# A change to a kernel

A Trainium2 kernel in raw Bass. Each change is traced through the code before it is run; then its result is given, and at the end why.

## The inputs

From the reference program:

~~~python
kernel_name = 'mk_conv_preact_d4_conv_nhwc256_r4_b1da8f'
~~~

The reference program's inputs, by name, type and shape:

~~~text
x: float32 [2, 64, 64, 64]
L0_conv_gcn_weight: float32 [256, 256]
L0_conv_gcn_bias: float32 [256]
L0_conv_gcn_qw: float32 [64, 256]
L0_conv_gcn_qb: float32 [64]
L0_conv_gcn_kw: float32 [64, 256]
L0_conv_gcn_kb: float32 [64]
L0_conv_gcn_vw: float32 [256, 256]
L0_conv_gcn_vb: float32 [256]
L0_conv_qw: float32 [64, 256]
L0_conv_qb: float32 [64]
L0_conv_kw: float32 [64, 256]
L0_conv_kb: float32 [64]
L0_conv_vw: float32 [256, 256]
L0_conv_vb: float32 [256]
L1_conv_W_in: float32 [256, 64]
L1_conv_W_conv: float32 [128, 1, 4]
L1_conv_b_conv: float32 [128]
L1_conv_W_xproj: float32 [36, 128]
L1_conv_W_dt: float32 [128, 4]
L1_conv_b_dt: float32 [128]
L1_conv_A_log: float32 [128, 16]
L1_conv_D_param: float32 [128]
L1_conv_W_out: float32 [64, 128]
L1_conv_gamma: float32 [64]
L1_conv_beta: float32 [64]
L2_conv_t_norm_w: float32 [2, 64]
L2_conv_t_Win: float32 [2, 64, 296]
L2_conv_t_Wconv: float32 [2, 160, 4]
L2_conv_t_bconv: float32 [2, 160]
L2_conv_t_dt_bias: float32 [2, 8]
L2_conv_t_A_log: float32 [2, 8]
L2_conv_t_D: float32 [2, 8]
L2_conv_t_gn_w: float32 [2, 128]
L2_conv_t_Wout: float32 [2, 128, 64]
L2_conv_b_norm_w: float32 [2, 64]
L2_conv_b_Win: float32 [2, 64, 296]
L2_conv_b_Wconv: float32 [2, 160, 4]
L2_conv_b_bconv: float32 [2, 160]
L2_conv_b_dt_bias: float32 [2, 8]
L2_conv_b_A_log: float32 [2, 8]
L2_conv_b_D: float32 [2, 8]
L2_conv_b_gn_w: float32 [2, 128]
L2_conv_b_Wout: float32 [2, 128, 64]
L3_conv_t_norm_w: float32 [2, 64]
L3_conv_t_Win: float32 [2, 64, 296]
L3_conv_t_Wconv: float32 [2, 160, 4]
L3_conv_t_bconv: float32 [2, 160]
L3_conv_t_dt_bias: float32 [2, 8]
L3_conv_t_A_log: float32 [2, 8]
L3_conv_t_D: float32 [2, 8]
L3_conv_t_gn_w: float32 [2, 128]
L3_conv_t_Wout: float32 [2, 128, 64]
L3_conv_b_norm_w: float32 [2, 64]
L3_conv_b_Win: float32 [2, 64, 296]
L3_conv_b_Wconv: float32 [2, 160, 4]
L3_conv_b_bconv: float32 [2, 160]
L3_conv_b_dt_bias: float32 [2, 8]
L3_conv_b_A_log: float32 [2, 8]
L3_conv_b_D: float32 [2, 8]
L3_conv_b_gn_w: float32 [2, 128]
L3_conv_b_Wout: float32 [2, 128, 64]
~~~

## The kernel

This version passes the check below. Parts that the changes do not touch are left out, as marked.

~~~python
from contextlib import ExitStack
import concourse.bass as bass
from concourse import mybir
F32 = mybir.dt.float32
BF16 = mybir.dt.bfloat16
ALU = mybir.AluOpType
ACT = mybir.ActivationFunctionType
AX = mybir.AxisListType
NB, L, CH = 2, 64, 64
P = NB * CH
TOK = L * L
BANK = 512
NCHUNK = TOK // BANK
NGROUP = L // 8
NH, HP, NS = 8, 16, 16
PADL = L + 3
# ... lines 17 to 20 left out
WORK = 6400
LAST1 = S1 + 2
# ... lines 23 to 29 stand in the diff
             ("nw", 1), ("gnw", 2), ("wo0", 128), ("wo1", 128)]
L0_COLS = [("gq", 128), ("gk", 128), ("gv", 512), ("gw", 512), ("gb", 2), ("gqb", 1), ("gkb", 1), ("gvb", 2),
           ("q", 128), ("qb", 1), ("k", 128), ("kb", 1), ("v", 512), ("vb", 256)]
L1_COLS = [("winx_a", 128), ("winx_b", 128), ("wca", 128), ("wcb", 128), ("wz", 128), ("wxp", 128), ("wdt", 128), ("bconv", 1),
           ("bdt", 1), ("alog", 16), ("dp", 1), ("wout", 64), ("gamma", 1), ("beta", 1)]
def width(cols):
    return sum(n for _, n in cols)
def spans(cols):
    at, out = 0, {}
# ... lines 39 to 42 left out
def program(nc, x, consts, pool_sel, state_sel, l0w, l1w, callw, out):
    ctx = ExitStack()
    with ctx:
# ... lines 46 to 48 left out
        def sg(name):
            if name not in sems:
                sems[name] = ctx.enter_context(nc.semaphore(name))
            return sems[name]
        class Order:
            def __init__(self, eng, name, base=0):
                self.eng, self.name, self.base, self.n = eng, name, base, 0
            def __call__(self, ins):
                self.n += 1
                ins.then_inc(sg(self.name), 1)
                self.eng.wait_ge(sg(self.name), self.base + self.n)
        bank = [ctx.enter_context(nc.psum_tensor(f"bank{i}", [128, BANK], F32))[:, :] for i in range(8)]
        X = sb("X", TOK)
        Y = sb("Y", TOK)
        XP = sb("XP", 1 + L * PADL + 7)
        XN = XP[:, 0:TOK]
        Z2 = sb("Z2", 2 * TOK)
        O = sb("O", TOK)
        SS = sb("SS", TOK)
        SQ = sb("SQ", TOK)
# ... lines 69 to 75 left out
        def C(name, parts=128):
            a, b = Cs[name]
            return cst[0:parts, a:b]
        ident = C("ident")
        XN3, O3, Y3 = (t.rearrange("p (i j) -> p i j", j=L) for t in (XN, O, Y))
        Z24 = Z2.rearrange("p (h i j) -> p h i j", h=2, j=L)
        XP3 = XP[:, 1:1 + L * PADL].rearrange("p (q l) -> p q l", l=PADL)
        def group_of(t3, direction, g):
            if direction == 0:
                return t3[:, :, 8 * g:8 * g + 8].rearrange("p i j -> p j i")
            return t3[:, 8 * g:8 * g + 8, :]
        def grid(t):
            return t.rearrange("p (q l) -> p q l", l=L)
        def xn_group(g):
            return XP3[:, 8 * g:8 * g + 8, 3:3 + L]
        cols_dram = nc.dram_tensor("decay_cols_kept", (2, 3, 128, 512), BF16, kind="Internal").ap()
        squares = [O[:, BANK * h:BANK * h + BANK] for h in range(2)]
# ... lines 93 to 96 left out
        XS = [[work[:, 2048 + SEQS * (2 * i + b):2048 + SEQS * (2 * i + b + 1)] for b in range(2)] for i in range(2)]
        BB = work[:, 4192:5216]
        LHS = [work[:, 5216 + 512 * i:5728 + 512 * i].bitcast(BF16) for i in range(2)]
        RHS = [SS[:, 2048 * i:2048 * i + 2048].bitcast(BF16) for i in range(2)]
        SPLIT = {name: [extra[:, 256 * (3 * i + j):256 * (3 * i + j) + 256].bitcast(BF16) for j in range(3)]
                 for i, name in enumerate("FEPQ")}
        C2 = extra[:, 3072:3584]
        TX, TBC = SQ[:, 0:512], SQ[:, 512:1024]
# ... lines 105 to 114 stand in the diff
        Dhalf = FW[:, 768:1280]
        bias_x = FW[:, 1280:1536].bitcast(BF16)
# ... lines 117 to 119 left out
        expA, hbbc = small[:, 16:17], small[:, 56:57]
# ... lines 121 to 147 left out
                        call(m, n, d, m * 4 + n * 2 + d)
                mod_post(m)
# ... lines 150 to 156 stand in the diff
                front(s, 0)
            for t in range(-2, NK1 * S1 + 5):
# ... lines 159 to 161 left out
        def y_value(m, n, d):
            return m * 5 + n * 2 + d + 1
        @block.sync
        def _(sp):
            sp.dma_start(cst, consts).then_inc(sg("constants_loaded"), 16)
            for b in range(NB):
                sp.dma_start(Otok[:, :, b, :], x_tok[b].rearrange("(t p) c -> p t c", p=128)).then_inc(
                    sg("x_loaded"), 16)
            sp.dma_start(w0, l0w).then_inc(sg("stage0_weights_loaded"), 16)
            sp.dma_start(poolS, pool_sel).then_inc(sg("stage0_weights_loaded"), 16)
            sp.dma_start(w1, l1w).then_inc(sg("stage1_weights_loaded"), 16)
            sp.dma_start(stateS, state_sel).then_inc(sg("stage1_weights_loaded"), 16)
            for d in range(2):
                sp.dma_start(raws[d], callw[d]).then_inc(sg(f"block_weights_loaded{d}"), 16)
            def call(m, n, d, c):
                def rows_of_x(g):
                    sp.wait_ge(sg("normed"), c * 8 + g + 1)
                    if g >= 2:
                        sp.wait_ge(sg("x_projected"), c * 16 + 2 * (g - 1))
                        sp.wait_ge(sg("bc_projected"), c * 8 + g - 1)
                    a = SEQS * g
                    for b in range(NB):
                        own, dst = XP[64 * b:64 * b + 64, :], XS[g % 2][b]
                        sp.dma_start(dst[0:64, :], own[:, a + 1:a + 1 + SEQS]).then_inc(sg(f"x_rows{g % 2}"), 16)
                        sp.dma_start(dst[64:128, :], own[:, a:a + SEQS]).then_inc(sg(f"x_rows{g % 2}"), 16)
                def rows_of_decay(g):
# ... lines 188 to 213 stand in the diff
                    rows_of_x(g)
                    rows_of_decay(g)
                if c + 2 < 8:
                    sp.wait_ge(sg(f"block_done{d}"), m * 2 + n + 1)
                    sp.dma_start(raws[d], callw[c + 2]).then_inc(sg(f"block_weights_loaded{d}"), 16)
            rounds(sp, lambda m: None, call, lambda m: None)
            for b in range(NB):
                sp.wait_ge(sg("out_turned"), 8)
                sp.dma_start(out_tok[b].rearrange("(t p) c -> p t c", p=128), Otok[:, :, b, :]).then_inc(
                    sg("output_stored"), 16)
            sp.wait_ge(sg("output_stored"), 32)
# ... lines 225 to 229 left out
        def _(pe):
            mm, tr = nc.tensor.matmul, nc.tensor.transpose
            def groupnorm(g):
                pe.wait_ge(sg("gn_sum"), g + 1)
                mm(bank[7][:, 0:1], C("pair"), small[:, 0:1], start=True, stop=True).then_inc(sg("gn_mean"), 1)
                pe.wait_ge(sg("gn_square"), g + 1)
                mm(bank[7][:, 8:9], C("pair"), small[:, 2:3], start=True, stop=True).then_inc(sg("gn_var"), 1)
# ... lines 237 to 321 left out
            def stage1():
# ... lines 323 to 325 left out
                def front(s, f):
# ... lines 327 to 340 left out
                    if s == 8:
                        pe.wait_ge(sg("s1_xd"), f + 1)
                        pe.wait_ge(sg("s1_z"), f + 1)
                        mm(bank[1], W1("wdt")[96:128, :], xd[96:128, :], start=True, stop=True,
                           tile_position=(96, 0)).then_inc(sg("s1_dtp"), 1)
                def slot(t):
# ... lines 347 to 364 left out
                    if 0 <= ta < NK1 * S1:
# ... lines 366 to 368 left out
                        mm(bank[7], ident, hc[ta % 4], start=(ta % S1 == 0), stop=(ta % S1 == S1 - 1),
                           skip_group_check=True).then_inc(sg("s1_acc"), 1)
# ... lines 371 to 381 left out
                for ch in range(NCHUNK):
                    pe.wait_ge(sg("ln_square"), ch + 1)
                    mm(bank[ch], C("mean64"), SQ[:, BANK * ch:BANK * ch + BANK], start=True,
                       stop=True).then_inc(sg("ln_var"), 1)
            def call(m, n, d, c):
                raw = raws[d]
# ... lines 388 to 420 stand in the diff
                        if k >= 1:
                            pe.wait_ge(sg("x_ready"), c * 16 + k)
                        mm(bank[3], ones_b[0:32, :], bias_x[0:32, :], start=True, stop=False, skip_group_check=True)
                    for j in (2 * half, 2 * half + 1):
# ... lines 425 to 432 left out
                def project_bc(g):
# ... lines 434 to 436 left out
                    for t, at in ((0, 3), (1, 1)):
                        for j in range(4):
                            src = XS[g % 2][j % 2].rearrange("p (q l) -> p q l", l=PADL)[:, :, at:at + L]
                            last = mm(bank[6][32 * j:32 * j + 32, :], wbc[t][:, 32 * j:32 * j + 32], src,
                                      start=(t == 0), stop=(t == 1), tile_position=(0, 32 * j),
                                      skip_group_check=True)
                    last.then_inc(sg("bc_projected"), 1)
                def scores(g):
# ... lines 445 to 449 left out
                def decay_logs(u):
# ... lines 451 to 454 left out
                    if u % 8 == 0:
                        pe.wait_ge(sg(f"decay_cols{r}"), (c * 4 + u // 16 + 1) * 96)
# ... lines 457 to 459 left out
                    mm(bank[2], rows[32:64, :], cols[32:64, :, :], start=True, stop=True,
                       tile_position=(32, 0)).then_inc(sg("decay_logs2"), 1)
                    if u >= 2:
                        pe.wait_ge(sg("decay_least"), c * L + u - 1)
                    mm(bank[u % 2], rows[0:32, :], cols[0:32, :, :], start=True, stop=True,
                       tile_position=(0, 0)).then_inc(sg("decay_logs1"), 1)
                def y(u):
# ... lines 467 to 472 stand in the diff
                    xs = X2[k % 2][:, 256 * j:256 * j + 256]
                    for hd in range(2):
                        for by, first_ in ((Dhalf, True), (MM[u % 2], False)):
                            for h4 in range(4):
                                h = 4 * hd + h4
                                a = 256 * hd + 64 * j
                                last = mm(bank[4 + k % 2][32 * h4:32 * h4 + 32, a:a + 64],
                                          xs[:, 32 * h:32 * h + 32], by[:, 64 * h:64 * h + 64],
                                          start=first_, stop=not first_, tile_position=(0, 32 * h4),
# ... lines 482 to 493 stand in the diff
                        last = mm(bank[7], wog[hd], Z2[:, TOK * hd + BANK * g:TOK * hd + BANK * g + BANK],
                                  start=(hd == 0), stop=(hd == 1))
                    last.then_inc(sg("out_psum"), 1)
                for tau in range(FIRST, LAST):
                    if 0 <= tau - 1 < L:
# ... lines 499 to 509 stand in the diff
            turn_in()
            groupnorm(0)
# ... lines 512 to 517 left out
        def _(act):
            A = nc.scalar.activation
            def groupnorm(g):
                act.wait_ge(sg("gn_centre"), g + 1)
                A(SQ, X, ACT.Square, bias=small[:, 1:2], accum_out=small[:, 2:3]).then_inc(sg("gn_square"), 1)
                act.wait_ge(sg("gn_var"), g + 1)
                A(small[:, 3:4], bank[7][:, 8:9], ACT.Ln, bias=C("eps5")).then_inc(sg("gn_log"), 1)
                act.wait_ge(sg("gn_log"), g + 1)
                A(small[:, 4:5], small[:, 3:4], ACT.Exp, scale=-0.5).then_inc(sg("gn_scale"), 1)
            def softplus_exp(prefix, v, e, r, base):
# ... lines 528 to 530 left out
                A(e, e, ACT.Exp, scale=-1.0).then_inc(sg(prefix + "_e"), 1)
                act.wait_ge(sg(prefix + "_e"), base + 1)
                A(r, e, ACT.Ln, bias=C("two")).then_inc(sg(prefix + "_log"), 1)
                act.wait_ge(sg(prefix + "_log"), base + 1)
                A(r, r, ACT.Exp, scale=-1.0).then_inc(sg(prefix + "_exp"), 1)
# ... lines 536 to 597 left out
            def slot(t_):
                k, s = t_ // S1, t_ % S1
                te = t_ + 2
                if te < NK1 * S1:
# ... lines 602 to 609 left out
                    A(dA[te % 2][:, :, 1:L], dt1[(te // S1) % 2].rearrange("p (s l) -> p s l", l=L)[:, :, 1:L],
                      ACT.Exp, scale=negA[:, te % S1:te % S1 + 1]).then_inc(sg("s1_dA"), 1)
                if next_front(t_) is not None:
                    front(s, next_front(t_))
                if k >= 1 and s == 4:
                    act.wait_ge(sg("s1_out"), k)
                    A(O3[:, :, (k - 1) * J1:k * J1].rearrange("p i j -> p j i"),
                      bank[1][:, 0:256].rearrange("p (j i) -> p j i", i=L), ACT.Copy).then_inc(sg("s1_stored"), 1)
# ... lines 618 to 620 left out
            chunks = [slice(BANK * ch, BANK * ch + BANK) for ch in range(NCHUNK)]
            for ch, at in enumerate(chunks):
                act.wait_ge(sg("ln_centred"), ch + 1)
                A(SQ[:, at], O[:, at], ACT.Square).then_inc(sg("ln_square"), 1)
            for ch, at in enumerate(chunks):
                act.wait_ge(sg("ln_var"), ch + 1)
                A(SS[:, at], bank[ch], ACT.Ln, bias=C("eps5")).then_inc(sg("ln_log"), 1)
                act.wait_ge(sg("ln_log"), ch + 1)
                A(SS[:, at], SS[:, at], ACT.Exp, scale=-0.5).then_inc(sg("ln_scale"), 1)
            def call(m, n, d, c):
                raw = raws[d]
                def W(name):
                    a, b = Ws[name]
                    return raw[:, a:b]
                nc.scalar.preload_act_table_set(LN_EXP)
# ... lines 636 to 671 stand in the diff
                        if k >= 1:
                            act.wait_ge(sg("x_ready"), c * 16 + k)
                        A(TX, bank[3], ACT.Tanh, scale=0.5).then_inc(sg("x_tanh"), 1)
                    g = every(tau, 8, -7, NGROUP)
                    if g is not None:
# ... lines 677 to 679 left out
                        A(TBC, bank[6], ACT.Tanh, bias=hbbc, scale=0.5).then_inc(sg("bc_tanh"), 1)
                        act.wait_ge(sg("bc_tanh"), c * 8 + g + 1)
                        A(bank[6], bank[6], ACT.Identity, bias=W("bbc")).then_inc(sg("bc_biased"), 1)
                    g = every(tau, 8, 10, NGROUP)
                    if g is not None:
                        act.wait_ge(sg("gated"), c * 16 + 2 * g + 2)
                        if g >= 1:
                            act.wait_ge(sg("squares_psum"), c * 8 + g)
# ... lines 688 to 694 stand in the diff
                        act.wait_ge(sg("gate_log"), c * 8 + g + 1)
                        A(gate, gate, ACT.Exp, scale=-0.5).then_inc(sg("gate_scale"), 1)
            rounds(act, lambda m: groupnorm(m + 2), call, lambda m: None)
            for k in range(1, 8, 2):
                act.wait_ge(sg("out_in_psum"), k + 1)
                A(O[:, BANK * k:BANK * k + BANK], bank[k], ACT.Copy).then_inc(sg("out_turned"), 1)
        @block.gpsimd
        def _(pool):
# ... lines 703 to 715 left out
            g.tensor_copy(ones_b[0:32, :], C("ones")[0:32, :])
# ... lines 717 to 720 left out
            for r in range(2):
                for h in range(8):
                    last = g.tensor_copy(RHS[r][0:64, 512 * h:512 * h + 512].rearrange("p (u l) -> p u l", l=L),
                                         C("dec_rhs")[0:64, L * h:L * h + L].unsqueeze(1).broadcast_to([64, 8, L]))
# ... lines 725 to 739 stand in the diff
                    pool.wait_ge(sg("decay_ready"), c * L + u + 1)
                    if u >= 2:
                        pool.wait_ge(sg("y_psum"), c * L + u - 1)
                    g.tensor_tensor(MM[u % 2].rearrange("p (h l) -> p h l", l=L),
                                    DK[u % 3].rearrange("p (h l) -> p h l", l=L),
# ... lines 745 to 748 left out
        def _(dve):
            v = nc.vector
            for k in range(0, 8, 2):
                dve.wait_ge(sg("in_turned"), k + 1)
                v.tensor_copy(X[:, BANK * k:BANK * k + BANK], bank[k]).then_inc(sg("x_placed"), 1)
            dve.wait_ge(sg("x_placed"), 8)
            def groupnorm(g, dst, ready):
                v.tensor_reduce(small[:, 0:1], X, AX.X, ALU.add).then_inc(sg("gn_sum"), 1)
# ... lines 757 to 759 left out
                v.tensor_scalar(dst, X, small[:, 1:2], small[:, 4:5], ALU.add, ALU.mult).then_inc(sg(ready), 1)
# ... lines 761 to 866 left out
            def softplus(k, x, e, r, y, order):
                if k == 0:
                    order(v.tensor_tensor(r, r, e, ALU.mult))
                elif k == 1:
                    order(v.tensor_tensor(y, r, r, ALU.mult))
                elif k == 2:
                    order(v.tensor_scalar(e, y, LOG1P[4], None, ALU.mult))
                elif k < 6:
                    order(v.scalar_tensor_tensor(e, e, LOG1P[6 - k], y, ALU.add, ALU.mult))
                elif k == 6:
                    order(v.scalar_tensor_tensor(e, e, LOG1P[0], r, ALU.add, ALU.mult))
                else:
                    order(v.scalar_tensor_tensor(x, x, 0.0, e, ALU.max, ALU.add))
# ... lines 880 to 948 left out
            chunks = [slice(BANK * ch, BANK * ch + BANK) for ch in range(NCHUNK)]
            for ch, at in enumerate(chunks):
                dve.wait_ge(sg("ln_mean"), ch + 1)
                v.tensor_tensor(O[:, at], O[:, at], bank[ch], ALU.subtract).then_inc(sg("ln_centred"), 1)
            dve.wait_ge(sg("ln_centred"), NCHUNK)
            order = Order(dve, "ln_order")
            for ch, at in enumerate(chunks):
                dve.wait_ge(sg("ln_scale"), ch + 1)
                order(v.scalar_tensor_tensor(O[:, at], O[:, at], W1("gamma"), SS[:, at], ALU.mult, ALU.mult))
                order(v.scalar_tensor_tensor(X[:, at], O[:, at], W1("beta"), X[:, at], ALU.add, ALU.add))
            v.memset(small[:, 59:60], 0.0).then_inc(sg("ln_done"), 1)
            def call(m, n, d, c):
                raw = raws[d]
# ... lines 962 to 973 stand in the diff
                order = Order(dve, "fold_order", c * 5)
                bx, third = W("bx")[0:32, :], [C("thirds")[0:32, j:j + 1] for j in range(3)]
                order(v.tensor_copy(bias_hi[0:32, :], bx))
                order(v.tensor_tensor(bias_rest[0:32, :], bx, bias_hi[0:32, :], ALU.subtract))
                order(v.tensor_copy(bias_mid[0:32, :], bias_rest[0:32, :]))
                order(v.tensor_tensor(bias_rest[0:32, :], bias_rest[0:32, :], bias_mid[0:32, :], ALU.subtract))
# ... lines 980 to 982 left out
                    sg("bias_parts"), 1)
# ... lines 984 to 1043 stand in the diff
                        dve.wait_ge(sg("y_psum"), c * L + 4 * (k - 1))
                    for b in range(NB):
# ... lines 1046 to 1051 left out
                def gate_b(g):
# ... lines 1053 to 1060 left out
                def gate_c(g):
                    v.scalar_tensor_tensor(C2[0:64, :], TBC[64:128, :], 1.0, bank[6][64:128, :], ALU.add,
                                           ALU.mult).then_inc(sg("bc_ready"), 1)
                def scale_scores(g):
# ... lines 1065 to 1067 left out
                    v.tensor_tensor(grid(GM[g % 2]), grid(bank[6]), C("diag2").unsqueeze(1).broadcast_to([128, 8, L]),
                                    ALU.mult).then_inc(sg("gm_ready"), 1)
                def gate_y(k):
                    dve.wait_ge(sg("y_psum"), c * L + 4 * k + 4)
# ... lines 1072 to 1077 stand in the diff
                    v.tensor_tensor(grown, bank[7], gate, ALU.mult).then_inc(sg("scaled"), 1)
                    dve.wait_ge(sg("scaled"), c * 8 + g + 1)
                    yq = group_of(Y3, d, g)
                    v.tensor_tensor(yq, yq, grid(grown), ALU.add).then_inc(sg("grown"), 1)
                for tau in range(FIRST, LAST):
                    u = tau + 2
                    if 0 <= u < L:
                        dve.wait_ge(sg("decay_logs1"), c * L + u + 1)
                        dve.wait_ge(sg("d2_copied"), c * L + u + 1)
# ... lines 1087 to 1097 stand in the diff
                dve.wait_ge(sg("grown"), c * NGROUP + NGROUP)
                v.tensor_copy(small[:, 62:63], small[:, 60:61]).then_inc(sg("y_ready"), 1)
                dve.wait_ge(sg("y_ready"), y_value(m, n, d) + 1)
# ... lines 1101 to 1103 left out
            def leave(m):
                v.tensor_tensor(X, X, Y, ALU.add).then_inc(sg("x_added"), 1)
# ... lines 1106 to 1109 left out
            for k in range(0, 8, 2):
                dve.wait_ge(sg("out_in_psum"), k + 1)
                v.tensor_copy(O[:, BANK * k:BANK * k + BANK], bank[k]).then_inc(sg("out_turned"), 1)
def _constants():
# ... lines 1114 to 1130 left out
    for k, sign in ((0, 1.0), (32, -1.0)):
        for j in range(3):
            for h in range(8):
                rhs[k + 6 + 8 * j + h] = col // 64 == h
# ... lines 1135 to 1140 stand in the diff
    c["mask16"] = np.where((p[:, None] // 8) == k16[None, :], 0.0, -1e30)
    c["maskbc"] = np.where(b[:, None] == k16[None, :], 0.0, -1e30)
    c["ones"] = np.ones((128, 128))
    c["eps6"], c["eps6x4"], c["eps5"] = (np.full((128, 1), e) for e in (1e-6, 4e-6, 1e-5))
    pos = np.linspace(0.0, 15.0, 64).astype(f)
    lo = (5 * l) // 21
# ... lines 1147 to 1168 left out
def _pack(cols, given):
    import numpy as np
    out = np.zeros((128, width(cols)), np.float32)
    at = spans(cols)
    for name, a in given.items():
        lo, hi = at[name]
# ... lines 1175 to 1191 left out
def _stage1(w):
# ... lines 1193 to 1201 left out
    for at in (0, 32, 64):
# ... lines 1203 to 1205 left out
    wdt = np.zeros((128, 128), np.float32)
# ... lines 1207 to 1212 left out
def _block(norm_w, Win, Wconv, bconv, dt_bias, A_log, D, gn_w, Wout):
# ... lines 1214 to 1232 left out
    for hd in range(2):
        wz = np.zeros((2, 64, 4, 2, 16), np.float32)
# ... lines 1235 to 1239 left out
    wdt = np.zeros((2, 64, 48), np.float32)
    for b in range(2):
        wdt[b, :, 16 + 8 * b:24 + 8 * b] = Win[:, 288:296]
    g["wdt"], g["bdt"] = wdt.reshape(128, 48), np.tile(dt_bias, 16)
# ... lines 1244 to 1269 left out
~~~

## The check

Each version is built for the chip and then run in the instruction-level simulator with its race detector on. The run must end, and the outputs must be finite and agree with the reference within bounds. A version can fail by a data race, a semaphore race, a deadlock, NaN or inf, wrong values, a read of memory that it has not written, or a refusal by the build. The simulator fills memory that was never written with NaN and refuses most reads of bytes that still belong to an earlier tile. The race detector takes semaphore waits and drains, with what follows from them, as order. Queue order serves between TensorE's matmuls and transposes, except in the row-tile case below; on another engine it does not order a compute instruction's write after an earlier compute instruction's read, whatever the distance. It also counts as data races, when nothing orders them, two engines on one PSUM bank and 32-partition quadrant, reads included; two matmuls from different row tiles of one tiling mode into one bank and quadrant; and two Pool instructions in which different Q7 cores both read or both write the same 16 partitions, the cores being counted from each operand's start partition. A wait on an engine's compute instruction covers its earlier compute instructions. Most reads of SBUF or PSUM bytes last written under another tensor's name are refused, padding included.

## Change 1, to the kernel above

~~~diff
--- before.py
+++ after.py
@@ -23,7 +23,7 @@
 LN_EXP = "natural_log_exp_and_others"
 LOG1P = (2.00000000788, 0.666663159351, 0.400248537234, 0.279614188352, 0.281746572615)
 CONST_COLS = [("ident", 128), ("mean64", 128), ("pair", 128), ("ssum", 128), ("diag2", 64), ("stack", 64),
-              ("restart", 512), ("dec_rhs", 512), ("dec_lhs", 128), ("thirds", 3), ("two", 1), ("mask16", 16), ("maskbc", 16), ("ones", 128), ("eps6", 1), ("eps6x4", 1), ("eps5", 1),
+              ("restart", 512), ("dec_rhs", 512), ("dec_lhs", 128), ("thirds", 3), ("mean2", 32), ("widen", 128), ("two", 1), ("mask16", 16), ("maskbc", 16), ("ones", 128), ("eps6", 1), ("eps6x4", 1), ("eps5", 1),
               ("interp", 512), ("wy", 64)]
 CALL_COLS = [("wx", 128), ("cxa", 128), ("cxb", 128), ("wbc", 128), ("cbca", 128), ("cbcb", 128),
              ("bx", 128), ("bbc", 1), ("wz0", 128), ("wz1", 128), ("wdt", 48), ("bdt", 1), ("alog", 1), ("dh", 8),
@@ -105,10 +105,17 @@
         GM = [SQ[:, 1024 + 512 * i:1536 + 512 * i] for i in range(2)]
         MM = [SQ[:, 2048 + 512 * i:2560 + 512 * i] for i in range(2)]
         DK = [SQ[:, 3072:3584], SQ[:, 3584:4096], O[:, 3072:3584]]
-        tz = [SQ[:, 512 * i:512 * i + 512] for i in range(4)]
+        scale2 = [O[:, 512 * i:512 * i + 512] for i in range(2)]
+        wide = [2, 3, 4, 5, 6, 7, 0, 1]
         DT, dte, dtr, dty = (O[:, 512 * i:512 * i + 512] for i in range(4))
         dA_, dF, dE, dL = (O[:, 2048 + 512 * i:2560 + 512 * i] for i in range(4))
         dP, dQ, rest_v, rest_p = (SQ[:, 2048 + 512 * i:2560 + 512 * i] for i in range(4))
+        rest_e = SQ[:, 1536:2048]
+        tz = [dte, dtr, dty]
+        def z_place(i):
+            return (i % 3, (4, 5, 7)[i % 3]) if i < 8 else (2, 7)
+        Z_SLOTS = {-8: (3, 4), -7: (5, 6), -6: (7,), -5: (8,), -3: (9,), -1: (10,), 1: (11,), 3: (12,), 5: (13,),
+                   7: (14,), 9: (15,)}
         wxa, wxb = FW[:, 0:128], FW[:, 128:256]
         wbc = [FW[:, 256 + 128 * t:384 + 128 * t] for t in range(2)]
         wog = [FW[:, 512 + 128 * h:640 + 128 * h] for h in range(2)]
@@ -150,7 +157,7 @@
         def every(tau, period, offset, count):
             i, r = divmod(tau - offset, period)
             return i if r == 0 and 0 <= i < count else None
-        LAST, FIRST = L + 15, -9
+        LAST, FIRST = L + 16, -9
         RH, RC = 4, 4
         def slots_of_states(slot, front):
             for s in range(S1):
@@ -188,26 +195,30 @@
                     if g >= 2:
                         sp.wait_ge(sg("decay_logs1"), c * L + 8 * (g - 1))
                         sp.wait_ge(sg("decay_logs2"), c * L + 8 * (g - 1))
-                    for k, name in enumerate("PQ"):
+                    for k, (name, ready) in enumerate((("P", "split_P"), ("Q", "split_Q"))):
+                        if g == 0:
+                            sp.wait_ge(sg(ready), c + 1)
                         for j in range(3):
-                            r0 = 32 * k + 2 * j
-                            sp.dma_start(RHS[g % 2][r0:r0 + 2, :], cols_dram[k, j, 16 * g:16 * g + 16, :].rearrange(
-                                "(b h) n -> b (h n)", h=8)).then_inc(sg(f"decay_cols{g % 2}"), 16)
                             l0 = 32 * k + 6 + 8 * j
                             for b in range(NB):
                                 rows = slice(16 * g + 8 * b, 16 * g + 8 * b + 8)
                                 sp.dma_start(LHS[g % 2][l0:l0 + 8, :].rearrange("p (u b l) -> p u b l", b=2, l=L)[
                                     :, :, b, :], SPLIT[name][j][rows, :].rearrange("h (u l) -> h u l", l=L)).then_inc(
                                     sg(f"decay_rows{g % 2}"), 16)
+                    if g == 0:
+                        sp.wait_ge(sg("decay_stored"), (c + 1) * 96)
+                    for k in range(2):
+                        for j in range(3):
+                            r0 = 32 * k + 2 * j
+                            sp.dma_start(RHS[g % 2][r0:r0 + 2, :], cols_dram[k, j, 16 * g:16 * g + 16, :].rearrange(
+                                "(b h) n -> b (h n)", h=8)).then_inc(sg(f"decay_cols{g % 2}"), 16)
                 rows_of_x(0)
                 rows_of_x(1)
-                sp.wait_ge(sg("split_p"), c + 1)
-                for k, name in enumerate("FE"):
+                sp.wait_ge(sg("zeroed"), 1)
+                for k, (name, ready) in enumerate((("F", "split_F"), ("E", "split_E"))):
+                    sp.wait_ge(sg(ready), c + 1)
                     for j in range(3):
                         sp.dma_start(cols_dram[k, j], SPLIT[name][j]).then_inc(sg("decay_stored"), 16)
-                sp.wait_ge(sg("split_v"), c + 1)
-                sp.wait_ge(sg("decay_stored"), (c + 1) * 96)
-                sp.wait_ge(sg("zeroed"), 1)
                 rows_of_decay(0)
                 rows_of_decay(1)
                 for g in range(2, NGROUP):
@@ -388,33 +399,39 @@
                 def W(name):
                     a, b = Ws[name]
                     return raw[:, a:b]
-                for ch in range(NCHUNK):
-                    pe.wait_ge(sg("squared"), c * NCHUNK + (ch + 1))
-                    mm(bank[ch], C("mean64"), SQ[:, BANK * ch:BANK * ch + BANK], start=True,
-                       stop=True).then_inc(sg("norm_ms"), 1)
+                for g in range(NGROUP):
+                    pe.wait_ge(sg(f"squared{g % 2}"), c * 4 + g // 2 + 1)
+                    j = 32 * (g % 4)
+                    last = mm(bank[g // 4][j:j + 32, :], C("mean2"), SQ[:, BANK * g:BANK * g + BANK], start=True,
+                              stop=True, tile_position=(0, j), skip_group_check=True)
+                    if g % 4 == 3:
+                        last.then_inc(sg("norm_ms"), 1)
+                for g in range(NGROUP):
+                    pe.wait_ge(sg("norm_scale"), c * 2 + g // 4 + 1)
+                    if g == 6:
+                        pe.wait_ge(sg("norm_log"), c * 2 + 2)
+                    j = 32 * (g % 4)
+                    mm(bank[wide[g]], C("widen")[j:j + 32, :], scale2[g // 4][j:j + 32, :], start=True, stop=True,
+                       tile_position=(j, 0)).then_inc(sg("norm_wide"), 1)
                 pe.wait_ge(sg(f"block_weights_loaded{d}"), (m * 2 + n) * 16 + 16)
                 def z(i):
-                    if i >= 4:
-                        pe.wait_ge(sg("z_ready"), c * 16 + (i - 3))
-                    else:
-                        pe.wait_ge(sg("norm_log"), c * NCHUNK + (i + 1))
-                        pe.wait_ge(sg("normed"), c * NCHUNK + (i // 2 + 1))
-                    mm(bank[i % 4], W(f"wz{i % 2}"), xn_group(i // 2), start=True, stop=True).then_inc(
-                        sg("z_psum"), 1)
-                for i in range(4):
-                    z(i)
-                pe.wait_ge(sg("normed"), c * NCHUNK + NCHUNK)
+                    t, to = z_place(i)
+                    if i >= 8:
+                        pe.wait_ge(sg("z_ready"), c * 16 + i)
+                    elif i >= 3:
+                        pe.wait_ge(sg("z_ready"), c * 16 + (i - 2))
+                    mm(bank[to], W(f"wz{i % 2}"), xn_group(i // 2), start=True, stop=True).then_inc(sg("z_psum"), 1)
                 for g in range(4):
+                    pe.wait_ge(sg("normed"), c * NCHUNK + 2 * g + 2)
                     for x_ in range(2):
-                        last = mm(bank[4][32 * g:32 * g + 32, :], W("wdt")[:, 16 - 16 * x_:48 - 16 * x_],
+                        last = mm(bank[2][32 * g:32 * g + 32, :], W("wdt")[:, 16 - 16 * x_:48 - 16 * x_],
                                   xn_group(2 * g + x_), start=(x_ == 0), stop=(x_ == 1), tile_position=(0, 32 * g),
                                   skip_group_check=True)
                 last.then_inc(sg("dt_psum"), 1)
-                for i in range(4, 16):
+                for i in range(3):
                     z(i)
                 pe.wait_ge(sg("folded"), c + 1)
                 pe.wait_ge(sg("dt_added"), c + 1)
-                pe.wait_ge(sg("z_ready"), c * 16 + 16)
                 def project_x(k, half):
                     if half == 0:
                         pe.wait_ge(sg(f"x_rows{k // 2 % 2}"), (c * 4 + k // 4 + 1) * 64)
@@ -467,6 +484,7 @@
                     k, j = u // 4, u % 4
                     if j == 0:
                         pe.wait_ge(sg("x_ready"), c * 16 + k + 1)
+                        pe.wait_ge(sg("z_ready"), c * 16 + 8)
                         if k >= 2:
                             pe.wait_ge(sg("gated"), c * 16 + k - 1)
                     pe.wait_ge(sg("mixed"), c * L + u + 1)
@@ -482,12 +500,12 @@
                                           skip_group_check=True)
                     last.then_inc(sg("y_psum"), 1)
                 def sum_squares(g):
-                    pe.wait_ge(sg("gated_squared"), c * 8 + g + 1)
+                    pe.wait_ge(sg("squares_added"), c * 8 + g + 1)
                     if g >= 1:
                         pe.wait_ge(sg("scaled"), c * 8 + g)
-                    for hd in range(2):
-                        last = mm(bank[7], C("ssum"), squares[hd], start=(hd == 0), stop=(hd == 1))
-                    last.then_inc(sg("squares_psum"), 1)
+                    else:
+                        pe.wait_ge(sg("z_ready"), c * 16 + 16)
+                    mm(bank[7], C("ssum"), squares[0], start=True, stop=True).then_inc(sg("squares_psum"), 1)
                 def project_out(g):
                     pe.wait_ge(sg("gate_log"), c * 8 + g + 1)
                     for hd in range(2):
@@ -499,11 +517,13 @@
                         y(tau - 1)
                     if 0 <= tau + 3 < L:
                         decay_logs(tau + 3)
+                    for i in Z_SLOTS.get(tau, ()):
+                        z(i)
                     for half in range(2):
                         k = every(tau, 4, half - 6, 16)
                         if k is not None:
                             project_x(k, half)
-                    for offset, work_ in ((-8, project_bc), (-4, scores), (11, sum_squares), (13, project_out)):
+                    for offset, work_ in ((-8, project_bc), (-4, scores), (12, sum_squares), (14, project_out)):
                         g = every(tau, 8, offset, NGROUP)
                         if g is not None:
                             work_(g)
@@ -636,36 +656,44 @@
                 act.wait_ge(sg(f"block_weights_loaded{d}"), (m * 2 + n) * 16 + 16)
                 A(expA, W("alog"), ACT.Exp).then_inc(sg("expA_ready"), 1)
                 act.wait_ge(sg("y_ready"), y_value(m, n, d))
-                for g, at in enumerate(chunks):
-                    A(grid(SQ[:, at]), group_of(Y3, d, g), ACT.Square).then_inc(sg("squared"), 1)
-                for ch, at in enumerate(chunks):
-                    act.wait_ge(sg("norm_ms"), c * NCHUNK + (ch + 1))
-                    A(O[:, at], bank[ch], ACT.Ln, bias=C("eps6")).then_inc(sg("norm_log"), 1)
-                    act.wait_ge(sg("norm_log"), c * NCHUNK + (ch + 1))
-                    A(O[:, at], O[:, at], ACT.Exp, scale=-0.5).then_inc(sg("norm_scale"), 1)
+                for g in range(0, NGROUP, 2):
+                    A(grid(SQ[:, BANK * g:BANK * g + BANK]), group_of(Y3, d, g), ACT.Square).then_inc(
+                        sg("squared0"), 1)
+                for half in range(2):
+                    act.wait_ge(sg("norm_ms"), c * 2 + half + 1)
+                    A(scale2[half], bank[half], ACT.Ln, bias=C("eps6")).then_inc(sg("norm_log"), 1)
+                    act.wait_ge(sg("norm_log"), c * 2 + half + 1)
+                    A(scale2[half], scale2[half], ACT.Exp, scale=-0.5).then_inc(sg("norm_scale"), 1)
                 softplus_exp("dt", DT, dte, dtr, c)
-                for i in range(16):
-                    if i == 8:
-                        nc.scalar.preload_act_table_set(LN_EXP)
-                        act.wait_ge(sg("dt_bounded"), c + 1)
-                        A(dL, dL, ACT.Ln).then_inc(sg("dL_ready"), 1)
-                    act.wait_ge(sg("z_psum"), c * 16 + (i + 1))
-                    if i >= 4:
-                        act.wait_ge(sg("z_ready"), c * 16 + (i - 3))
-                    A(tz[i % 4], bank[i % 4], ACT.Tanh, scale=0.5).then_inc(sg("z_tanh"), 1)
+                act.wait_ge(sg("dt_bounded"), c + 1)
+                A(dL, dL, ACT.Ln).then_inc(sg("dL_ready"), 1)
+                for j, (src, ready) in enumerate(((dE, "dE_ready"), (rest_e, "rest_E"))):
+                    act.wait_ge(sg(ready), c + 1)
+                    A(SPLIT["E"][j], src, ACT.Copy).then_inc(sg("cast_E"), 1)
+                def z(i):
+                    t, at_ = z_place(i)
+                    act.wait_ge(sg("z_psum"), c * 16 + i + 1)
+                    if i >= 8:
+                        act.wait_ge(sg("z_ready"), c * 16 + i)
+                    elif i >= 3:
+                        act.wait_ge(sg("z_ready"), c * 16 + (i - 2))
+                    A(tz[t], bank[at_], ACT.Tanh, scale=0.5).then_inc(sg("z_tanh"), 1)
+                for i in range(3):
+                    z(i)
                 act.wait_ge(sg("folded"), c + 1)
-                act.wait_ge(sg("z_ready"), c * 16 + 16)
                 for tau in range(FIRST, LAST):
-                    u = tau + 1
-                    if 0 <= u < L:
-                        act.wait_ge(sg("decay_least"), c * L + u + 1)
-                        A(DK[u % 3], DK[u % 3], ACT.Exp).then_inc(sg("decay_ready"), 1)
                     u = tau + 2
                     if 0 <= u < L:
                         act.wait_ge(sg("decay_logs2"), c * L + u + 1)
                         if u >= 2:
                             act.wait_ge(sg("decay_least"), c * L + u - 1)
                         A(D2C[u % 2], bank[2], ACT.Copy).then_inc(sg("d2_copied"), 1)
+                    u = tau + 1
+                    if 0 <= u < L:
+                        act.wait_ge(sg("decay_least"), c * L + u + 1)
+                        A(DK[u % 3], DK[u % 3], ACT.Exp).then_inc(sg("decay_ready"), 1)
+                    for i in Z_SLOTS.get(tau, ()):
+                        z(i)
                     k = every(tau, 4, -4, 16)
                     if k is not None:
                         act.wait_ge(sg("x_projected"), c * 16 + k + 1)
@@ -688,7 +716,7 @@
                         for hd in range(2):
                             last = A(squares[hd], Z2[:, TOK * hd + BANK * g:TOK * hd + BANK * g + BANK], ACT.Square)
                         last.then_inc(sg("gated_squared"), 1)
-                    g = every(tau, 8, 12, NGROUP)
+                    g = every(tau, 8, 13, NGROUP)
                     if g is not None:
                         act.wait_ge(sg("squares_psum"), c * 8 + g + 1)
                         A(gate, bank[7], ACT.Ln, bias=C("eps6x4")).then_inc(sg("gate_log"), 1)
@@ -725,15 +753,13 @@
             last.then_inc(sg("zeroed"), 1)
             pool.wait_ge(sg("zeroed"), 1)
             def call(m, n, d, c):
-                order = Order(pool, "split_order_p", c * 6)
-                for name, src, ready in (("F", dF, "dF_ready"), ("E", dE, "dE_ready")):
-                    hi, mid, lo = SPLIT[name]
-                    pool.wait_ge(sg(ready), c + 1)
-                    order(g.tensor_copy(hi, src))
-                    order(g.tensor_tensor(rest_p, src, hi, ALU.subtract))
-                    order(g.tensor_copy(mid, rest_p))
-                    last = g.tensor_tensor(lo, rest_p, mid, ALU.subtract)
-                last.then_inc(sg("split_p"), 1)
+                order = Order(pool, "split_order_p", c * 3)
+                hi, mid, lo = SPLIT["F"]
+                pool.wait_ge(sg("dF_ready"), c + 1)
+                order(g.tensor_copy(hi, dF))
+                order(g.tensor_tensor(rest_p, dF, hi, ALU.subtract))
+                order(g.tensor_copy(mid, rest_p))
+                g.tensor_tensor(lo, rest_p, mid, ALU.subtract).then_inc(sg("split_F"), 1)
                 for u in range(L):
                     if u % 8 == 0:
                         pool.wait_ge(sg("gm_ready"), c * 8 + u // 8 + 1)
@@ -962,12 +988,24 @@
                 def W(name):
                     a, b = Ws[name]
                     return raw[:, a:b]
+                dve.wait_ge(sg("y_ready"), y_value(m, n, d))
+                for g in range(1, NGROUP, 2):
+                    yg = group_of(Y3, d, g)
+                    v.tensor_tensor(grid(SQ[:, BANK * g:BANK * g + BANK]), yg, yg, ALU.mult).then_inc(
+                        sg("squared1"), 1)
                 dve.wait_ge(sg("zeroed"), 1)
                 dve.wait_ge(sg(f"block_weights_loaded{d}"), (m * 2 + n) * 16 + 16)
                 v.tensor_tensor(wxa, W("wx"), W("cxa"), ALU.mult)
                 v.tensor_tensor(wxb, W("wx"), W("cxb"), ALU.mult)
                 for tp, cw in ((0, "cbca"), (1, "cbcb")):
                     v.tensor_tensor(wbc[tp], W("wbc"), W(cw), ALU.mult)
+                for g in range(NGROUP):
+                    dve.wait_ge(sg("norm_wide"), c * NCHUNK + (g + 1))
+                    v.scalar_tensor_tensor(xn_group(g), group_of(Y3, d, g), W("nw"), grid(bank[wide[g]]), ALU.mult,
+                                           ALU.mult).then_inc(sg("normed"), 1)
+                dve.wait_ge(sg("normed"), c * NCHUNK + NCHUNK)
+                dve.wait_ge(sg("dt_psum"), c + 1)
+                v.tensor_scalar(DT, bank[2], W("bdt"), None, ALU.add).then_inc(sg("dt_added"), 1)
                 for hd in range(2):
                     v.tensor_scalar(wog[hd], W(f"wo{hd}"), W("gnw")[:, hd:hd + 1], None, ALU.mult)
                 v.tensor_scalar(hbbc, W("bbc"), 0.5, None, ALU.mult)
@@ -984,60 +1022,53 @@
                 dve.wait_ge(sg("bias_parts"), 2 * c + 1)
                 v.tensor_tensor(bias_mid[0:32, :], bias_mid[0:32, :], bias_hi[0:32, :], ALU.add).then_inc(
                     sg("bias_parts"), 1)
+                order = Order(dve, "block_order", c * 17)
+                dve.wait_ge(sg("dt_exp"), c + 1)
+                for i in range(8):
+                    softplus(i, DT, dte, dtr, dty, order)
+                v.tensor_scalar(dL, DT, 1e-36, 0.125, ALU.max, ALU.mult).then_inc(sg("dt_bounded"), 1)
+                dve.wait_ge(sg("expA_ready"), c + 1)
+                order(v.tensor_scalar(dA_, DT, expA, -1.0, ALU.mult, ALU.mult))
+                v.tensor_tensor_scan(dF, C("restart"), dA_, 0.0, ALU.mult, ALU.add).then_inc(sg("dF_ready"), 1)
+                dve.wait_ge(sg("dF_ready"), c + 1)
+                v.tensor_tensor(dE, dF, dA_, ALU.subtract).then_inc(sg("dE_ready"), 1)
+                dve.wait_ge(sg("dE_ready"), c + 1)
+                dve.wait_ge(sg("dL_ready"), c + 1)
+                order(v.tensor_tensor(dP, dL, dF, ALU.subtract))
+                dve.wait_ge(sg("cast_E"), 2 * c + 1)
+                v.tensor_tensor(rest_e, dE, SPLIT["E"][0], ALU.subtract).then_inc(sg("rest_E"), 1)
+                hi, mid, lo = SPLIT["P"]
+                order(v.tensor_copy(hi, dP))
+                order(v.tensor_tensor(rest_v, dP, hi, ALU.subtract))
+                order(v.tensor_copy(mid, rest_v))
+                v.tensor_tensor(lo, rest_v, mid, ALU.subtract).then_inc(sg("split_P"), 1)
+                dve.wait_ge(sg("cast_E"), 2 * c + 2)
+                v.tensor_tensor(SPLIT["E"][2], rest_e, SPLIT["E"][1], ALU.subtract).then_inc(sg("split_E"), 1)
+                hi, mid, lo = SPLIT["Q"]
+                order(v.tensor_tensor(dQ, dL, dE, ALU.add))
+                order(v.tensor_copy(hi, dQ))
+                dve.wait_ge(sg("split_P"), c + 1)
+                order(v.tensor_tensor(rest_v, dQ, hi, ALU.subtract))
+                order(v.tensor_copy(mid, rest_v))
+                v.tensor_tensor(lo, rest_v, mid, ALU.subtract).then_inc(sg("split_Q"), 1)
                 dve.wait_ge(sg("bias_parts"), 2 * c + 2)
                 v.tensor_tensor(bias_x[0:32, :].rearrange("p (u x) -> p u x", x=128),
                                 bias_mid[0:32, :].unsqueeze(1).broadcast_to([32, 4, 128]),
                                 bias_rest[0:32, :].unsqueeze(1).broadcast_to([32, 4, 128]), ALU.add)
-                dve.wait_ge(sg("expA_ready"), c + 1)
                 v.scalar_tensor_tensor(Dhalf.rearrange("p (h l) -> p h l", l=L),
                                        W("dh").unsqueeze(2).broadcast_to([128, 8, L]), 0.5,
                                        C("stack").unsqueeze(1).broadcast_to([128, 8, L]), ALU.mult,
                                        ALU.mult).then_inc(sg("folded"), 1)
-                dve.wait_ge(sg("y_ready"), y_value(m, n, d))
-                for g in range(NGROUP):
-                    dve.wait_ge(sg("norm_scale"), c * NCHUNK + (g + 1))
-                    v.scalar_tensor_tensor(xn_group(g), group_of(Y3, d, g), W("nw"),
-                                           grid(O[:, BANK * g:BANK * g + BANK]), ALU.mult, ALU.mult).then_inc(
-                        sg("normed"), 1)
-                dve.wait_ge(sg("normed"), c * NCHUNK + NCHUNK)
-                dve.wait_ge(sg("dt_psum"), c + 1)
-                v.tensor_scalar(DT, bank[4], W("bdt"), None, ALU.add).then_inc(sg("dt_added"), 1)
-                order = Order(dve, "block_order", c * 17)
-                def split(name, src):
-                    hi, mid, lo = SPLIT[name]
-                    order(v.tensor_copy(hi, src))
-                    order(v.tensor_tensor(rest_v, src, hi, ALU.subtract))
-                    order(v.tensor_copy(mid, rest_v))
-                    return v.tensor_tensor(lo, rest_v, mid, ALU.subtract)
-                for i in range(16):
-                    ch, hd = i // 2, i % 2
+                def gate_z(i):
+                    t, at_ = z_place(i)
                     dve.wait_ge(sg("z_tanh"), c * 16 + (i + 1))
-                    v.scalar_tensor_tensor(Z2[:, TOK * hd + BANK * ch:TOK * hd + BANK * ch + BANK], tz[i % 4], 1.0,
-                                           bank[i % 4], ALU.add, ALU.mult).then_inc(sg("z_ready"), 1)
-                    if i < 4:
-                        if i == 0:
-                            dve.wait_ge(sg("dt_exp"), c + 1)
-                        softplus(2 * i, DT, dte, dtr, dty, order)
-                        softplus(2 * i + 1, DT, dte, dtr, dty, order)
-                    if i == 4:
-                        v.tensor_scalar(dL, DT, 1e-36, 0.125, ALU.max, ALU.mult).then_inc(sg("dt_bounded"), 1)
-                        order(v.tensor_scalar(dA_, DT, expA, -1.0, ALU.mult, ALU.mult))
-                    if i == 5:
-                        v.tensor_tensor_scan(dF, C("restart"), dA_, 0.0, ALU.mult, ALU.add).then_inc(
-                            sg("dF_ready"), 1)
-                        dve.wait_ge(sg("dF_ready"), c + 1)
-                        v.tensor_tensor(dE, dF, dA_, ALU.subtract).then_inc(sg("dE_ready"), 1)
-                        dve.wait_ge(sg("dE_ready"), c + 1)
-                    if i == 8:
-                        dve.wait_ge(sg("dL_ready"), c + 1)
-                        order(v.tensor_tensor(dP, dL, dF, ALU.subtract))
-                        order(v.tensor_tensor(dQ, dL, dE, ALU.add))
-                    if i == 10:
-                        split("P", dP)
-                    if i == 12:
-                        split("Q", dQ).then_inc(sg("split_v"), 1)
-                dve.wait_ge(sg("split_v"), c + 1)
-                dve.wait_ge(sg("split_p"), c + 1)
+                    a = TOK * (i % 2) + BANK * (i // 2)
+                    v.scalar_tensor_tensor(Z2[:, a:a + BANK], tz[t], 1.0, bank[at_], ALU.add, ALU.mult).then_inc(
+                        sg("z_ready"), 1)
+                for i in range(3):
+                    gate_z(i)
+                for name in ("split_P", "split_Q", "split_E", "split_F"):
+                    dve.wait_ge(sg(name), c + 1)
                 def gate_x(k):
                     dve.wait_ge(sg("x_tanh"), c * 16 + k + 1)
                     if k >= 2:
@@ -1072,6 +1103,9 @@
                     z = Z2.rearrange("p (h n) -> p h n", h=2)[:, :, 256 * k:256 * k + 256]
                     v.tensor_tensor(z, bank[4 + k % 2].rearrange("p (h n) -> p h n", h=2), z, ALU.mult).then_inc(
                         sg("gated"), 1)
+                def add_squares(g):
+                    dve.wait_ge(sg("gated_squared"), c * 8 + g + 1)
+                    v.tensor_tensor(squares[0], squares[0], squares[1], ALU.add).then_inc(sg("squares_added"), 1)
                 def grow(g):
                     dve.wait_ge(sg("out_psum"), c * 8 + g + 1)
                     dve.wait_ge(sg("gate_scale"), c * 8 + g + 1)
@@ -1087,11 +1121,13 @@
                         if u >= 3:
                             dve.wait_ge(sg("mixed"), c * L + u - 2)
                         v.tensor_tensor(DK[u % 3], bank[u % 2], D2C[u % 2], ALU.min).then_inc(sg("decay_least"), 1)
+                    for i in Z_SLOTS.get(tau, ()):
+                        gate_z(i)
                     for offset, work_ in ((-3, gate_x), (5, gate_y)):
                         k = every(tau, 4, offset, 16)
                         if k is not None:
                             work_(k)
-                    for offset, work_ in ((-6, gate_b), (-5, gate_c), (-2, scale_scores), (14, grow)):
+                    for offset, work_ in ((-6, gate_b), (-5, gate_c), (-2, scale_scores), (11, add_squares), (15, grow)):
                         g = every(tau, 8, offset, NGROUP)
                         if g is not None:
                             work_(g)
@@ -1135,6 +1171,8 @@
             for bb in range(2):
                 lhs[k + 2 * j + bb] = sign * (b == bb)
     c["dec_rhs"], c["dec_lhs"] = rhs, lhs
+    c["mean2"] = (b[:, None] == np.arange(32)[None, :]) / 64.0
+    c["widen"] = (p % 32)[:, None] == b[None, :]
     c["thirds"] = p[:, None] == np.arange(3)[None, :]
     c["two"] = np.full((128, 1), 2.0)
     k16 = np.arange(16) // 8
~~~

### Trace

1. Hunks in order.
- Constants gain `mean2` (32) and `widen` (128).
- Aliases: `scale2` = O[0:1024], `wide`, `rest_e` = SQ[1536:2048], `tz` = `dte`, `dtr`, `dty` (O[512:2048]), `z_place`, `Z_SLOTS`.
- LAST becomes L+16.
- SP waits on `split_P/Q/F/E` separately, and LHS loads go before RHS loads.
- PE: norm in banks 0 and 1, widening into banks 2..7,0,1, dt into bank 2, z into banks 4, 5, 7 and partly inside the loop, one matmul in `sum_squares`.
- ACT: half of the squares, two Ln/Exp pairs, casts of E, z slots, D2C ahead of the DK Exp.
- Pool: F split only.
- DVE: odd squares, a new order of the preamble, `gate_z`, `add_squares`, grow at 15.
- `_constants`: the two new matrices.

2. Constants. `mean2` is [128,32], with columns 0 and 1 holding 1/64 for batches 0 and 1 and the rest 0. `widen[p,q]` is 1 where p%32 equals b[q]. Rows j and j+1 of a quadrant hold the mean squares; the other 30 rows are 0, so Ln(0+1e-6) and Exp give 1000, finite, times 0. The widened value is the right batch's scale. Growth is 640 bytes per partition; the total cannot be formed from the printed lines.

3. Squares. ACT writes chunks 0,2,4,6 after `y_ready`; DVE writes 1,3,5,7 after the same wait. Does an old reader of SQ[1536:2048] (GM[1]) or SQ[2560:3072] (MM[1]) remain? `y_ready` follows `grown`, which follows `y_psum`, which follows `mixed`, so Pool and PE are finished. PE waits `squared{g%2}` >= c*4+g//2+1; each semaphore rises 4 per call: g=0 needs 1, g=3 needs 2, g=7 needs 4. Every chunk is covered.

4. Norm banks. g=0..3 write quadrants 0..3 of bank 0, g=4..7 of bank 1, each with start=True in its own quadrant and from the full row range. The zero region is bank by quadrant in the Trainium skill's PSUM page, so no group clears another. `norm_ms` rises at g=3 and 7; ACT waits c*2+1 and c*2+2. PE filling bank 1 while ACT reads bank 0 is two different banks.

5. Widening. g=0 uses row tile 0 into bank 2, g=3 row tile 96 into bank 5, g=6 row tile 64 into bank 0. Could bank 0 still be read or written by the mean matmuls? g>=4 waits `norm_scale` >= c*2+2, behind both Ln reads and `norm_ms`. Each widened matmul has its own bank, so no two row tiles share one. DVE waits `norm_wide` g+1 before it reads `bank[wide[g]]`.

6. dt in bank 2. Its first matmul waits `normed` >= c*8+2, so DVE has read bank 2 (g=0). The last pair waits 8. z(0..2) then write banks 4,5,7, whose widened data went into `normed` 3,4,6. DT and `dte` overlay `scale2`; DVE writes DT after `norm_wide` 8, and ACT writes `dte` after `dt_added`. Closed.

7. `block_order` base is c*17. Ordered calls: softplus 8, dA_ 1, dP 1, P split 3, dQ 1, Q split 3: total 17. `split_order_p` has 3 against c*3. Both match.

8. E split. ACT casts dE to hi (`cast_E` 2c+1), DVE forms `rest_e` (`rest_E`), ACT casts mid (2c+2), DVE forms lo (`split_E`). Is there a cycle with dL? DVE issues `dt_bounded`, dF and dE before waiting `dL_ready`; ACT issues the Ln before waiting `dE_ready`. No cycle. `rest_v` is reused for Q only after `split_P`. `rest_e` becomes GM[1] only after the `split_E` wait.

9. SP. The F store waits `split_F`, the E store `split_E`; RHS loads wait `decay_stored` (c+1)*96, six stores of 16. LHS loads at g=0 wait `split_P` and `split_Q`. RHS increments stay at 6*16=96 per group, as the PE wait expects. `zeroed` is waited before the loads into LHS and RHS. The SPLIT buffers' reads from the previous call end before `decay_cols` counts for F and E. For P and Q, PE's wait on `decay_rows` would lie in left-out lines.

10. z slots. z(3) needs `z_ready` 1, z(7) needs 5, z(8) needs 8, z(15) needs 15. z(7) is gated at tau=-6 on DVE and z(8) starts at -5 on PE. z(10) at tau=-1 follows `decay_logs(2)`, whose needs come from ACT and DVE at tau=-2 or -1, before their z(10) work. No loop of waits. Bank 7 carries z(8..15) one at a time, ACT and DVE reads being chained by `z_tanh` and `z_ready`. y(0) waits `z_ready` 8 before taking banks 4 and 5; `sum_squares(0)` waits 16 before bank 7.

11. Does z data reach `gate_y` in order? k=0 at tau 5 needs z 0,1; PE's `z_ready` 8 wait precedes `y_psum`. k=8 at tau 37 needs z 8,9; by then PE has passed the 16 wait at tau 12, so `y_psum` covers it. k=15 is covered too.

12. tz memory in the loop. `squares[1]` is tz[0], last used by z(6) at -7; ACT's first square waits `gated` c*16+2, behind DVE's reads. tz[2], O[1536:2048], is live to tau 9. The places of D2C, gate and grown are left out; gate and grown are first written after `squares_psum`, behind `z_ready` 16. The place of D2C stays unsettled and is not guessed.

13. `add_squares`: ACT at 8g+10, DVE at 8g+11, PE at 8g+12, ACT Ln at 8g+13, PE out at 8g+14, DVE grow at 8g+15. For g=7 the last is 71, below LAST=80. ACT's next squares wait `squares_psum`, which follows `squares_added`, so both halves have been read. The next gate write follows `scaled`. The sum over both halves equals the former two accumulating matmuls.

14. ACT's D2C before the DK Exp: at tau=0, u=2 waits `decay_logs2` 3 (PE at tau=-1) and `decay_least` 1. Neither needs the Exp that follows. No deadlock appears.

15. Bias: `bias_x` and Dhalf are now written after the softplus, still before `folded`, which PE awaits. bias_mid and bias_rest must survive the new interval. Their place is left out; no printed write reaches them.

16. Weighing: no printed line yields a fault. The riskiest new access is the long life of tz[2] and bank 7 inside the loop; the `z_ready` c*16+16 wait in `sum_squares` closes the bank. The remaining doubt is the unseen places of D2C and the bias parts. The forecast is a pass.

Verdict before the run: it passes the check (chance of passing: 80 in 100).

### Result

The version passed the check. It also gave the right result on a Trainium2 chip.

## Why change 1 passed

A near version failed with a data race:

~~~text
RaceCondition: Single-core race (core 0)
READ(O) without proper synchronization with prior op WRITE(O) which is DVE instruction #1118, but this READ is only synchronized with DVE instructions through #1116.
Prior Instruction I-31717 : DVE TensorTensor wait:S[dt_exp]>=2 out=[dt.float32@O_set+1024:[[4096, 128], [1, 512]]] in=[dt.float32@O_set+1024:[[4096, 128], [1, 512]], dt.float32@O_set+512:[[4096, 128], [1, 512]]] op=AluOpType.mult  update:S[block_order]++1
[cut]
~~~

From that version to this one:

~~~diff
--- before.py
+++ after.py
@@ -1023,5 +1023,5 @@
                 v.tensor_tensor(bias_mid[0:32, :], bias_mid[0:32, :], bias_hi[0:32, :], ALU.add).then_inc(
                     sg("bias_parts"), 1)
-                order = Order(dve, "block_order", c * 16)
+                order = Order(dve, "block_order", c * 17)
                 dve.wait_ge(sg("dt_exp"), c + 1)
                 for i in range(8):
~~~

One place where the change could break was the rewritten run of dependent DVE operations under `block_order`. `Order.__call__` increments the semaphore and waits for `base + n`, so `base` must equal everything earlier calls left there. The new sequence makes eight softplus calls, one for `dA_`, one for `dP`, three in the P split, one for `dQ` and three in the Q split: 17. `order = Order(dve, "block_order", c * 17)` matches.

The near version had `c * 16`. Call 0 leaves the semaphore at 17. In call 1 (the message's `dt_exp>=2`) the first wait is for 16+1=17, already met, so it orders nothing after the new multiply. The message names that write: O+1024 times O+512 into O+1024, which is `order(v.tensor_tensor(r, r, e, ALU.mult))` on `dtr` and `dte`. The unordered read is likely the next operation, `order(v.tensor_tensor(y, r, r, ALU.mult))`; the message does not print it.

The deciding count comes from the code. The message shows the missing order, and the Trainium skill's VectorE page states that the pipeline drain does not make a same-engine read-after-write safe. The chip result of the near version: not run.

The trace in hindsight. The forecast was right. Step 7 decided it: 8+1+1+3+1+3 is 17, against `c * 17`. Step 16 ranked `tz[2]` and bank 7 as riskiest, while the near version failed at the `block_order` base, which step 7 had already closed. Steps 6 (start of `softplus_exp`), 9 (`decay_rows` wait), 10 (waits of `decay_logs`), 12 (place of D2C) and 15 (place of the bias parts) rest on left-out lines. The pass settles those open doubts for the checked run.

To carry over. When operations sharing a running semaphore base are reordered or moved, count the increments per call and compare them with the multiplier of the base; one too few lets the next call's first wait pass at once.
